# A change to a kernel

A Trainium2 kernel in raw Bass. Each change is traced through the code before it is run; then its result is given, and at the end why.

## The inputs

From the reference program:

~~~python
kernel_name = 'mk_sandwich_d1_jaxref_r4_cb061b'
_drawn_inputs = setup_inputs
def setup_inputs(seed: int=0):
    np.random.seed(seed)
    _w = jnp.asarray
    def _L0_attn_setup():
        import jax, jax.numpy as jnp
        import numpy as np
        import math
        DIM = 256
        HEADS = 16
        HEAD_DIM = DIM // HEADS
        B, N = (1, 1024)
        key = jax.random.key(seed)
        k1, k2, k3, k4 = jax.random.split(key, 4)
        content = jax.random.normal(k1, (B, N, DIM), dtype=jnp.float32)
        Wq = jnp.eye(DIM, dtype=jnp.float32) + 0.02 * jax.random.normal(k2, (DIM, DIM), dtype=jnp.float32)
        Wk = jnp.eye(DIM, dtype=jnp.float32) + 0.02 * jax.random.normal(k3, (DIM, DIM), dtype=jnp.float32)
        Wv = jnp.eye(DIM, dtype=jnp.float32) + 0.02 * jax.random.normal(k4, (DIM, DIM), dtype=jnp.float32)
        return {'content': content, 'Wq': Wq, 'Wk': Wk, 'Wv': Wv}
    _L0_attn_in = _L0_attn_setup()
    def _L0_ffn_setup():
        import jax, jax.numpy as jnp
        import numpy as np
        B, S, D = (4, 512, 256)
        E, K = (8, 2)
        DFF = 4 * D
        key = jax.random.key(seed)
        k1, k2, k3, k4 = jax.random.split(key, 4)
        x = jax.random.normal(k1, (B, S, D), dtype=jnp.float32)
        router_w = jax.random.normal(k2, (D, E), dtype=jnp.float32) * (1.0 / np.sqrt(D))
        w_fc = jax.random.normal(k3, (E, D, DFF), dtype=jnp.float32) * (1.0 / np.sqrt(D))
        w_proj = jax.random.normal(k4, (E, DFF, D), dtype=jnp.float32) * (1.0 / np.sqrt(DFF))
        return {'x': x, 'router_w': router_w, 'w_fc': w_fc, 'w_proj': w_proj}
    _L0_ffn_in = _L0_ffn_setup()
    _d = {'L0_attn_content': _L0_attn_in['content'], 'L0_attn_Wq': _L0_attn_in['Wq'], 'L0_attn_Wk': _L0_attn_in['Wk'], 'L0_attn_Wv': _L0_attn_in['Wv'], 'L0_ffn_router_w': _L0_ffn_in['router_w'], 'L0_ffn_w_fc': _L0_ffn_in['w_fc'], 'L0_ffn_w_proj': _L0_ffn_in['w_proj']}
    _x0 = _d['L0_attn_content']
    _d['L0_attn_content'] = jax.random.normal(jax.random.fold_in(jax.random.key(seed), 1), (4, 1024, 256), dtype=_x0.dtype)
    del _x0
    return _d
def setup_inputs(seed=0):
    import zlib
    import numpy as np
    out = dict(_drawn_inputs(seed))
    spreads = {}
    factors = {}
    for name, (base, spread) in spreads.items():
        noise = np.random.default_rng([zlib.crc32(name.encode()), seed]).standard_normal(out[name].shape)
        drawn = base * np.exp(spread * noise) if base else spread * noise
        out[name] = jnp.asarray(drawn.astype(out[name].dtype))
    for name, factor in factors.items():
        out[name] = (out[name] * factor).astype(out[name].dtype)
    return out
~~~

## The kernel

This version passes the check below. Parts that the changes do not touch are left out, as marked.

~~~python
import concourse.bass as bass
from concourse import mybir
from contextlib import ExitStack
def sandwich(nc, x_d, wq_d, wk_d, wv_d, router_d, wfc_d, wproj_d, out_d):
    F32, BF16, I32, U32 = mybir.dt.float32, mybir.dt.bfloat16, mybir.dt.int32, mybir.dt.uint32
    ACT = mybir.ActivationFunctionType
    ALU = mybir.AluOpType
    AX = mybir.AxisListType
    ds = bass.ds
    P = 128
    NB, N, D = x_d.shape
    H, DH = 16, D // 16
    KC = D // P
    QT = N // P
    NH = NB * H
    TT = NB * QT
    E, _, FF = wfc_d.shape
    FC = FF // P
    TOPK = 2
    NT = TT * TOPK + E - 1
    NTOK = NB * N
    CT = 512
    TPC = CT // P
    CPB = N // CT
    TERMS = 6
    SROWS = TERMS * DH
    Q_SCALE = DH ** -0.5
# ... lines 28 to 30 left out
    qk_d = nc.dram_tensor("qk_parts", [2, 3, NB * D, N], BF16, kind="Internal").ap()
# ... lines 32 to 34 left out
    x_t = x_d.rearrange("b (i p) d -> p (b i) d", p=P)
# ... lines 36 to 39 left out
    with ctx:
        def sb(name, shape, dt=F32):
            return ctx.enter_context(nc.sbuf_tensor(name, shape, dt))
        def sem(name):
            return ctx.enter_context(nc.semaphore(name))
        wfc = sb("wfc", [P, E * WSTEP])
        arena = sb("arena", [P, E * WSTEP])
        yx = sb("yx", [P, TT, D])
        x1 = sb("x1", [P, TT, D])
        KB = 256
        GH = 4
        NSL = 3
        VW = DH + 1
        GQK = GH * 2 * KB
        v_sb = arena[:, 0:NH * QT * DH]
        a0 = NH * QT * DH
        slots = [arena[:, a0:a0 + 2 * GQK], arena[:, a0 + 2 * GQK:a0 + 4 * GQK], wfc[:, 6 * WSTEP:8 * WSTEP]]
        assert a0 + 4 * GQK <= E * WSTEP and 2 * GQK == 2 * WSTEP
# ... lines 58 to 72 stand in the diff
                 for s in range(NET)]
        w0 += NET * GH * 512
        md_sb = [wfc[:, w0 + s * GH * P:w0 + (s + 1) * GH * P].rearrange("p (h q) -> p h q", h=GH) for s in range(NET)]
        w0 += NET * GH * P
        vh = [wfc[:, w0 + s * GH * QT * VW:w0 + (s + 1) * GH * QT * VW].rearrange("p (h i d) -> p h i d", h=GH, d=VW)
              for s in range(NSL)]
# ... lines 79 to 85 left out
        else:
            pa = sb("pa", [P, 32 * KB])[:, :]
            pb = sb("pb", [P, 16 * KB])[:, :]
        xc = [pa[:, s * TPC * D:(s + 1) * TPC * D].rearrange("p (t d) -> p t d", d=D) for s in range(2)]
        o = 2 * TPC * D
        xnT = [pa[:, o + s * KC * CT:o + (s + 1) * KC * CT].rearrange("p (k t) -> p k t", k=KC) for s in range(2)]
# ... lines 92 to 99 stand in the diff
        mv = sb("mv", [P, 2, TPC, 2])
        std = sb("std", [P, 2, TPC])
        rstd = sb("rstd", [P, 2, TPC])
# ... lines 103 to 113 left out
        identb = sb("identb", [P, P], BF16)
# ... lines 115 to 119 left out
        rt = sb("rt", [P, N])
# ... lines 121 to 133 left out
        ones = sb("ones", [P, P], BF16)
# ... lines 135 to 139 left out
        base = sb("base", [P, E])
        posf = sb("posf", [P, TOPK, TT])
        posd = sb("posd", [P, TOPK, TT])
        lof = sb("lof", [P, TOPK, TT])
# ... lines 144 to 157 stand in the diff
        tab = sb("tab", [1, NT], I32)
        x2T = sb("x2T", [P, KC, CT])
        tmp_e = rt[:, 448:512].rearrange("p (a b) -> p a b", a=E)
        x2T_f = x2T[:, :, :].rearrange("p k t -> p (k t)")
        tmp = x2T_f[:, 0:TOPK * TT * E].rearrange("p (j t e) -> p j t e", j=TOPK, e=E)
# ... lines 163 to 179 left out
        def bk(i):
            return ps[:, i, :]
        s_w = sem("s_w")
        s_ident = sem("s_ident")
        s_const = sem("s_const")
        s_ones = sem("s_ones")
        s_x = [sem("s_x0"), sem("s_x1")]
# ... lines 187 to 190 left out
        s_xt = sem("s_xt")
        s_bias = sem("s_bias")
        s_xtc = sem("s_xtc")
        s_qk = sem("s_qk")
        s_p1 = sem("s_p1")
# ... lines 196 to 202 stand in the diff
        s_ld = [sem(f"s_ld{i}") for i in range(NSL)]
        s_S = sem("s_S")
        s_max = sem("s_max")
# ... lines 206 to 215 left out
        s_poz = sem("s_poz")
# ... lines 217 to 230 left out
        s_add = sem("s_add")
        s_x2 = sem("s_x2")
        s_x2t = sem("s_x2t")
        s_x2e = sem("s_x2e")
        s_lg = sem("s_lg")
        s_r = sem("s_r")
# ... lines 237 to 243 left out
        s_lo1 = sem("s_lo1")
        s_x2w = [sem(f"s_x2w{i}") for i in range(TT // TPC)]
        s_bz = sem("s_bz")
# ... lines 247 to 256 stand in the diff
        s_gt = sem("s_gt")
        s_gw = sem("s_gw")
# ... lines 259 to 264 left out
        s_w1 = sem("s_w1")
# ... lines 266 to 282 left out
        NGR = NH // GH
        MROW = 96
        MR = 3 * QT
        assert SROWS == MROW and N == 1024 and NGR == 16 and QT == 8
        HQ = QT // 2
# ... lines 288 to 345 left out
        G = TT // TPC
        ORDER = (0, 1, 2, 3, 4, 5, 7, 6)
# ... lines 348 to 350 left out
        def x2_done(g):
            return 2 * (g + 1) if 2 * g + 1 < NPAIR else NPAIR + 1 + FOURS.index(g)
# ... lines 353 to 370 left out
        def tail(at, p, k):
            if not isinstance(p, int) or p < NGR:
                return []
            return [n for n, x in enumerate(at) if x == U * (p - NGR) + k]
        def x_bank(i, kc):
            return 0 if i < IN_TAIL or kc == 0 else 4
        LG0 = (TT + 1) * E
        def lg_at(i):
# ... lines 379 to 385 stand in the diff
                return
            eng.wait_ge(s, v)
        NC = NB * CPB
        UNIT0, PER = 3, 8
        PRO = PER * (NC - UNIT0)
        assert U < PRO <= U + LAG_B
# ... lines 392 to 394 left out
        def groups(eng, body):
            body(1, 1, range(PRO - U, U))
            for p in range(2, 2 * NSL):
                body(p, p % NSL)
            with eng.Fori(0, (NGR - 1 - 2 * NSL) // NSL) as r:
                for u in range(NSL):
# ... lines 401 to 406 stand in the diff
        def _(sp):
            for s in range(CPB):
# ... lines 409 to 444 stand in the diff
            sp.dma_start(router[:, :, 0:E], router_d.rearrange("(k p) e -> p k e", p=P)).then_inc(s_rw, 16)
            for c in range(3):
                n = (TT + 1) // 3
                sp.dma_start(ys_t[:, n * c:n * (c + 1), :], zero.unsqueeze(1).to_broadcast([P, n, D])).then_inc(s_ysz, 16)
            sp.dma_start(x2_d[NTOK:NTOK + P, 0:D], zero).then_inc(s_ysz, 16)
            sp.dma_start(x2_d[NTOK:NTOK + P, D:DG], zero[:, 0:2]).then_inc(s_ysz, 16)
            wfc_v = wfc_d.rearrange("e (k p) f -> p (e k) f", p=P)
            wfc_s = wfc[:, :].rearrange("p (c f) -> p c f", f=FF)
            def load_wfc(c):
                sp.dma_start(wfc_s[:, c:c + 1, :], wfc_v[:, c:c + 1, :]).then_inc(s_wfc, 16)
            with sp.Fori(0, (NGR - 1 - NSL) // NSL) as r:
                for u in range(NSL):
                    sp.wait_ge(s_ST, NCH * (NSL * r + (u + 1)))
                    load_group(NSL * r + (NSL + u), u)
            sp.wait_ge(s_ST, NCH * (NGR - NSL))
# ... lines 460 to 464 left out
            def store_x2(i):
                g = ORDER[i]
                sp.wait_ge(s_x2, x2_done(g))
                sp.dma_start(x2_t[:, g * TPC:(g + 1) * TPC, 0:D], yx[:, g * TPC:(g + 1) * TPC, :]).then_inc(s_x2w[i], 16)
            def store_gate(i):
                g = ORDER[i]
                sp.wait_ge(s_gt, i + 1)
                sp.dma_start(x2_t[:, g * TPC:(g + 1) * TPC, D:DG], gate[:, g * TPC:(g + 1) * TPC, :]).then_inc(s_gw, 16)
            for i in range(4):
                store_x2(i)
            sp.wait_ge(s_ST, NCH * (NGR - 2))
            for e in (6, 7):
                load_wproj(e)
            sp.wait_ge(s_vc, NGR)
# ... lines 479 to 481 left out
            sp.wait_ge(s_ST, NCH * (NGR - 1))
# ... lines 483 to 485 left out
            sp.wait_ge(s_pv, NBU * NGR)
            for c in range(4 * KC):
                load_wfc(c)
            sp.wait_ge(s_T4, 2 * NGR)
            for c in range(4 * KC, 6 * KC):
                load_wfc(c)
# ... lines 492 to 501 stand in the diff
                sp.dma_start(out_t[:, g * TPC:(g + 1) * TPC, :], x1[:, g * TPC:(g + 1) * TPC, :]).then_inc(s_x1o, 16)
            for s in range(2):
                sp.wait_ge(s_ys[s], 16 * ((NT + 1 - s) // 2))
            for q in range(TT // TPC):
                sp.dma_start(yv[:, q * TPC:(q + 1) * TPC, :], ys_t[:, q * TPC:(q + 1) * TPC, :]).then_inc(s_yl[q], 16)
            sp.wait_ge(s_out, 16 * TT // TPC)
        @block.gpsimd
        def _(pool):
            pool.memset(cst0[:, :], 0.0).then_inc(s_zero, 1)
            pool.memset(ident[:, :], 0.0).then_inc(s_const, 1)
            pool.wait_ge(s_const, 1)
            pool.affine_select(out=ident[:, :], in_=ident[:, :], compare_op=ALU.not_equal, fill=1.0,
                               base=0, pattern=[[-1, P]], channel_multiplier=1).then_inc(s_ident, 1)
            pool.memset(lower[:, :], 1.0).then_inc(s_const, 1)
            pool.memset(tle[:, :, :], float(P)).then_inc(s_const, 1)
            pool.memset(ones[:, :], 1.0).then_inc(s_const, 1)
            pool.memset(causal[:, :], 1.0).then_inc(s_const, 1)
            pool.memset(identb[:, :], 0.0).then_inc(s_const, 1)
            pool.memset(dmask[:, :], 0.0).then_inc(s_const, 1)
            pool.memset(zero8[:, :], 0.0).then_inc(s_const, 1)
            for u in range(NSL):
                pool.memset(vh[u], 1.0).then_inc(s_const, 1)
            pool.memset(vone[:, 0:DH], 0.0).then_inc(s_const, 1)
            pool.memset(vone[:, DH:VW], 1.0).then_inc(s_const, 1)
# ... lines 526 to 528 left out
            pool.iota(iota_l[:, :], [[1, P]], base=0, channel_multiplier=0,
                      allow_small_or_imprecise_dtypes=True).then_inc(s_zero, 1)
            pool.iota(pcol[:, :], [[0, 1]], base=0, channel_multiplier=1,
                      allow_small_or_imprecise_dtypes=True).then_inc(s_zero, 1)
            pool.iota(trash[:, :], [[0, 1]], base=NTOK + P, channel_multiplier=1,
# ... lines 534 to 541 stand in the diff
                      allow_small_or_imprecise_dtypes=True).then_inc(s_const, 1)
            pool.wait_ge(s_const, NCONST - 6)
            pool.affine_select(out=lower[:, :], in_=lower[:, :], compare_op=ALU.is_gt, fill=0.0,
                               base=0, pattern=[[1, P]], channel_multiplier=-1).then_inc(s_const, 1)
            pool.affine_select(out=causal[:, :], in_=causal[:, :], compare_op=ALU.is_ge, fill=0.0, base=0,
                               pattern=[[1, P]], channel_multiplier=-1).then_inc(s_const, 1)
            pool.affine_select(out=identb[:, :], in_=identb[:, :], compare_op=ALU.not_equal, fill=1.0,
                               base=0, pattern=[[-1, P]], channel_multiplier=1).then_inc(s_const, 1)
            for part in range(3):
                if part:
                    pool.wait_ge(s_const, NCONST - 3 + part)
                pool.affine_select(out=dmask[:, :], in_=dmask[:, :], compare_op=ALU.not_equal, fill=1.0,
                                   base=-MROW - QT * part, pattern=[[-1, QT]],
                                   channel_multiplier=1).then_inc(s_const, 1)
            pool.affine_select(out=tle[:, :, :], in_=tle[:, :, :], compare_op=ALU.is_ge, fill=0.0,
# ... lines 557 to 563 stand in the diff
                pool.wait_ge(s_vary, m + 1)
                pool.tensor_tensor(rstd[:, 0, 0:n], mv[:, 0, 0:n, 1], mhalf[:, 0:n], ALU.pow).then_inc(s_rsy, 1)
# ... lines 566 to 571 left out
            def body(p, u, units=range(U)):
                for k in units:
                    for hl, back in due(at_parts, k):
# ... lines 575 to 580 left out
                        pool.tensor_tensor(parts_[:, 0, :], nm, zero8[:, :], ALU.add).then_inc(s_sp, 1)
# ... lines 582 to 584 left out
                        pool.tensor_tensor(parts_[:, 1, :], mres[:, s, :], zero8[:, :], ALU.add).then_inc(s_sp, 1)
# ... lines 586 to 645 left out
            def scatter(t):
                pool.wait_ge(s_yo, t + 1)
                if t:
                    pool.wait_ge(s_ys[(t - 1) % 2], 16 * ((t - 1) // 2 + 1))
                pool.indirect_dma_start(out=ys_d, in_=yslot[t % 2], in_offset=None,
# ... lines 651 to 660 stand in the diff
            pool.wait_ge(s_ysz, 16 * 5)
            pool.wait_ge(s_tok, 1)
            for t in range(3):
                gather(t)
            for t in range(NT):
                if t + 3 < NT:
                    gather(t + 3)
                scatter(t)
            pool.wait_ge(s_x1o, 16 * G)
            for q in range(G):
                pool.wait_ge(s_ap, q + 1)
                pool.dma_start(out_t[:, q * TPC:(q + 1) * TPC, :], yv[:, q * TPC:(q + 1) * TPC, :],
                               accum_op=ALU.add).then_inc(s_out, 16)
        @block.scalar
        def _(act):
# ... lines 676 to 686 left out
            def copy_xn(n, s, kc):
                act.wait_ge(s_xt, KC * n + kc + 1)
                wait_pos(act, s_qk, 4 * (n - 1))
                nc.scalar.copy(xnT[s][:, kc, :], bk(6 + kc)).then_inc(s_xtc, 1)
# ... lines 691 to 701 stand in the diff
                    i = TPC * (c % CPB) + 2 * j + t
                    dst = v_sb.rearrange("p (b h i d) -> p b h i d", b=NB, h=H, i=QT)[:, c // CPB, :, i, :]
                    ins = nc.scalar.copy(dst, bk(6 + j)[:, t * D:(t + 1) * D].rearrange("p (h d) -> p h d", h=H))
                ins.then_inc(s_ve, 1)
            def exp_gate(i):
                g = ORDER[i]
# ... lines 708 to 710 left out
            def copy_x2(i, kc):
                act.wait_ge(s_x2t, KC * i + kc + 1)
                nc.scalar.copy(x2T[:, kc, :], bk(x_bank(i, kc))).then_inc(s_x2e, 1)
            def copy_l(i):
# ... lines 715 to 717 left out
                nc.scalar.copy(lgT[:, :], bk(0)[:, 0:P]).then_inc(s_lc, 1)
            def body(p, u, units=range(U)):
                for k in units:
# ... lines 721 to 734 left out
                    for c, back in due(at_chunk, k):
# ... lines 736 to 748 left out
                        nc.scalar.activation(et_sb[b % NET][:, hl, :], bk(ebank(c, g)), ACT.Exp).then_inc(s_expB, 1)
# ... lines 750 to 754 left out
            for c in range(NC):
                for pos in range(PER):
# ... lines 757 to 767 left out
                    elif pos == 3:
                        values(c, 1)
                    elif pos == 4:
                        if c + 1 < NC:
                            copy_xn(c + 1, (c + 1) % 2, 0)
                        part1(4 * c + 1)
# ... lines 774 to 779 stand in the diff
                        if c + 2 < NC:
                            root_c(c + 2, c % 2)
                        part0(4 * c + 3)
                        part1(4 * c + 2)
                    for p, k in early(c, pos):
# ... lines 785 to 789 left out
            for i in range(IN_TAIL, G):
                for kc in range(KC):
                    copy_x2(i, kc)
                copy_l(i)
# ... lines 794 to 800 stand in the diff
            def mix(t, s):
                for hf in range(2):
                    act.wait_ge(s_fc, 2 * t + hf + 1)
                    wait_pos(act, s_pr, t - 1)
                    nc.scalar.activation(hidT[s][:, 4 * hf:4 * hf + 4, :],
                                         bk(1 + hf).rearrange("p (c t) -> p c t", c=4), ACT.Gelu).then_inc(s_ge, 1)
# ... lines 807 to 830 left out
        def _(pe):
# ... lines 832 to 843 left out
            def keys(n):
# ... lines 845 to 848 left out
                ty, cg = divmod(g, KC)
# ... lines 850 to 862 left out
            def chunk(p, u, c, back):
# ... lines 864 to 870 left out
                if is_corner(c):
                    hl, i = divmod(c // 4, HQ)
                    nc.tensor.matmul(bk(ebank(c, g)), qs[v][0:MROW + MR, hl, i * P:(i + 1) * P],
                                     ks[v][0:MROW + MR, hl, 512:1024], start=True, stop=True).then_inc(s_ST, 1)
# ... lines 875 to 882 left out
            def pieces(p, u, k):
                for n, back in due(at_piece, k):
                    if not live(p, back):
                        continue
# ... lines 887 to 892 stand in the diff
                        j = HALVES.index(hf)
                        wait_pos(pe, s_norm, 2 * (g - 1) + (j + 1))
                        pe.wait_ge(s_mtc, min(GH * g + M_BEFORE_PV[j], NH) if isinstance(g, int) else
# ... lines 896 to 910 left out
            def turn_x(i, kc):
                if i == 0 and kc == 0:
                    pe.wait_ge(s_max, QT * NH)
                pe.wait_ge(s_x2, x2_done(ORDER[i]))
# ... lines 915 to 918 left out
                else:
                    pe.wait_ge(s_expB, NCH * NGR)
# ... lines 921 to 925 left out
                ins.then_inc(s_x2t, 1)
# ... lines 927 to 935 left out
            def turn_back(i):
# ... lines 937 to 939 left out
                    pe.wait_ge(s_rp, CRP * (i - 1) + 1)
                pe.wait_ge(s_lc, i + 1)
# ... lines 942 to 947 stand in the diff
                wait_pos(pe, s_rp, CRP * (g - 1) + 1 if g else 0)
                nc.tensor.matmul(rank[:, g * TPC:(g + 1) * TPC, :], lower[:, :], oh_bf[:, g * TPC:(g + 1) * TPC, :],
                                 start=False, stop=False, skip_group_check=True)
                for t in range(g * TPC, (g + 1) * TPC):
                    ins = nc.tensor.matmul(rank[:, t + 1:TT + 1, :], ones[:, :],
# ... lines 953 to 955 left out
            def body(p, u, units=range(U)):
                for k in units:
# ... lines 958 to 977 left out
                    if live(p, 0):
                        hl, i = divmod(k, QT)
                        if k == 0:
                            pe.wait_ge(s_ld[u], 16 * 2 * TERMS * ((p - u) // NSL + 1) if isinstance(p, int) else
                                       (16 * 2 * TERMS // NSL) * (p + (NSL - u)))
                        wait_pos(pe, s_max, U * p + k - 1)
                        for hf in range(2):
                            ins = nc.tensor.matmul(bk(2 * (k % 2) + hf), qs[u][0:SROWS, hl, i * P:(i + 1) * P],
                                                   ks[u][0:SROWS, hl, hf * 512:(hf + 1) * 512], start=True, stop=True)
                        ins.then_inc(s_S, 1)
                    for hl, back in due(at_m, k):
# ... lines 989 to 994 stand in the diff
                        wait_pos(pe, s_norm, 2 * past + (M_HALF[hl] + 1) if not isinstance(p, int) or past >= 0 else 0)
                        nc.tensor.matmul(bk(turn_bank(hl, p - back))[MROW:MROW + MR, 0:P],
                                         mparts[:, hl % 2].rearrange("p s i -> p (s i)"), identb[:, :],
                                         start=True, stop=True).then_inc(s_mtp, 1)
                    for c, back in todo[1:]:
                        chunk(p, u, c, back)
# ... lines 1001 to 1007 stand in the diff
                        keys(4 * c + pos // 2)
                    elif pos in (1, 3):
                        values(c, pos // 2)
                    elif pos in (6, 7):
                        keys(4 * c + pos - 4)
                    elif c + 1 < NC:
                        turn(c + 1, (c + 1) % 2, pos - 4)
# ... lines 1015 to 1042 stand in the diff
                wait_pos(pe, s_me, t)
                for kc in range(KC):
                    ins = nc.tensor.transpose(bk(0)[:, kc * P:(kc + 1) * P], xslot[s][:, kc * P:(kc + 1) * P],
# ... lines 1046 to 1089 left out
        def _(dve):
            def ln_stats(src, s, n, s_chain, chain0, s_out_):
# ... lines 1092 to 1098 left out
                nc.vector.tensor_scalar(mv[:, s, 0:n, 1], mv[:, s, 0:n, 1], EPS, None, ALU.add).then_inc(s_out_, 1)
            CH = 2 * TPC + 1
            def stats_c(n, s, have):
                dve.wait_ge(s_x[s], have)
                ln_stats([xc[s][:, t, :] for t in range(TPC)], s, TPC, s_bn, CH * n, s_var)
            def bias_c(n, s):
                dve.wait_ge(s_std, n + 1)
                nc.vector.reciprocal(rstd[:, s, :], std[:, s, :]).then_inc(s_bn, 1)
                dve.wait_ge(s_bn, CH * (n + 1))
                nc.vector.scalar_tensor_tensor(out=negm[:, s, :], in0=mv[:, s, :, 0], scalar=-1.0, in1=rstd[:, s, :],
                                               op0=ALU.mult, op1=ALU.mult).then_inc(s_bias, 1)
            def rest(n):
                g = n % 4
# ... lines 1112 to 1118 stand in the diff
                g, n, (bank, c0) = ORDER[i], CRT * i, lg_at(i)
                tiles = ds(g * TPC, TPC)
                dve.wait_ge(s_lg, i + 1)
                nc.vector.tensor_copy(lg, bk(bank)[:, c0:c0 + TE].rearrange("p (t e) -> p t e", e=E)).then_inc(s_rt, 1)
# ... lines 1123 to 1132 left out
                nc.vector.tensor_tensor(gtmp[:, tiles], top[:, :, 1], top[:, :, 0], ALU.subtract).then_inc(s_d2, 1)
                dve.wait_ge(s_rt, n + 3)
                nc.vector.tensor_copy(choice, topi[:, :, 0:TOPK]).then_inc(s_rt, 1)
                dve.wait_ge(s_rt, n + 4)
                for j in range(TOPK):
                    ins = nc.vector.tensor_tensor(oh[:, j, tiles, :],
# ... lines 1139 to 1142 left out
                nc.vector.tensor_tensor(oh_bf[:, i * TPC:(i + 1) * TPC, :], oh[:, 0, tiles, :], oh[:, 1, tiles, :],
                                        ALU.add).then_inc(s_oh, 1)
            def place(i):
                g, n = ORDER[i], CRP * i
                tiles = ds(g * TPC, TPC)
                dve.wait_ge(s_rank, i + 1)
                for j in range(TOPK):
                    ins = nc.vector.tensor_tensor(slot_j[:, j], oh[:, j, tiles, :], rank[:, i * TPC:(i + 1) * TPC, :], ALU.mult)
# ... lines 1151 to 1156 left out
                nc.vector.tensor_copy(loi[:, 0, :, :], posf[:, :, tiles]).then_inc(s_lo, 1)
# ... lines 1158 to 1160 left out
                nc.vector.tensor_copy(lof[:, :, tiles], loi[:, 1, :, :]).then_inc(s_lo, 1)
                if i == 0:
                    dve.wait_ge(s_zero, NZERO)
# ... lines 1164 to 1171 stand in the diff
                nc.vector.tensor_scalar(gsum[:, :], e, 1.0, None, ALU.add).then_inc(s_gate, 1)
                dve.wait_ge(s_gate, 2 * i + 1)
                nc.vector.reciprocal(gate[:, tiles, 0], gsum[:, :]).then_inc(s_gate, 1)
                dve.wait_ge(s_gate, 2 * i + 2)
                nc.vector.scalar_tensor_tensor(out=gate[:, tiles, 1], in0=e, scalar=-1.0, in1=gate[:, tiles, 0],
                                               op0=ALU.add, op1=ALU.mult).then_inc(s_gt, 1)
# ... lines 1178 to 1183 left out
            def var_y(c0, n):
# ... lines 1185 to 1189 left out
                nc.vector.tensor_scalar(mv[:, 0, 0:n, 1], mv[:, 0, 0:n, 1], EPS, None, ALU.add).then_inc(s_vary, 1)
# ... lines 1191 to 1197 left out
            def add(t, j):
# ... lines 1199 to 1257 left out
            def body(p, u, units=range(U)):
                for k in units:
# ... lines 1260 to 1287 left out
                    for j, back in due(at_poc, k):
# ... lines 1289 to 1293 left out
                        nc.vector.tensor_copy(po_sb[:, hf * 512:(hf + 1) * 512], bk(6 + hf)).then_inc(s_poc, 1)
                    for j, back in due(at_norm, k):
# ... lines 1296 to 1301 left out
                        if hf == 0:
                            dve.wait_ge(s_expB, NCH * (g + 1))
                            nc.vector.tensor_tensor(den_t[:, :, :], o4[:, :, :, DH],
                                                    den_u[:, v].rearrange("p h i -> p i h"), ALU.add).then_inc(s_dt, 1)
                            dve.wait_ge(s_dt, g + 1)
                        nc.vector.reciprocal(rden[:, sl, :], den_t[:, :, :] if hf == 0 else o4[:, :, :, DH])\
                          .then_inc(s_rc, 1)
                        dve.wait_ge(s_rc, 2 * g + (j + 1))
                        hh, bb = (GH * g) % H, (GH * g) // H
                        dst = yx[:, ds(bb * QT + HQ * hf, HQ), ds(hh * DH, GH * DH)]
# ... lines 1312 to 1319 stand in the diff
            dve.wait_ge(s_const, NCONST)
            for c in range(NC):
                for pos in range(PER):
                    if pos == 0:
                        if c + 1 < NC:
                            bias_c(c + 1, (c + 1) % 2)
                        if c:
# ... lines 1327 to 1332 stand in the diff
                    elif pos == 7:
                        rest(4 * c + 2)
                    for p, k in early(c, pos):
                        body(p, p % NSL, (k,))
            rest(4 * NC - 1)
            dve.wait_ge(s_ve, 2 * NC)
            dve.wait_ge(s_mtc, GH)
            nc.vector.memset(ps[:, 6:8, :], 0.0).then_inc(s_poz, 1)
# ... lines 1341 to 1351 left out
            def link(ins):
                n_r[0] += 1
                ins.then_inc(s_r, 1)
                dve.wait_ge(s_r, n_r[0])
            dve.wait_ge(s_rank, G)
# ... lines 1357 to 1366 left out
            for j in range(TOPK):
                ins = nc.vector.tensor_tensor(tmp[:, j], oh[:, j], base[:, :].unsqueeze(1).to_broadcast([P, TT, E]),
                                              ALU.mult)
            nc.vector.tensor_tensor(posf[:, :, :], posf[:, :, :], lof[:, :, :], ALU.subtract)
            link(ins)
            for j in range(TOPK):
# ... lines 1373 to 1416 stand in the diff
                nc.vector.tensor_copy(w1[s], wfc[:, ds(off, WSTEP)]).then_inc(s_w1, 1)
            def copy_x(t, s):
                dve.wait_ge(s_mt, t + 1)
                nc.vector.scalar_tensor_tensor(out=gsel[:, ds(t, 1)], in0=xslot[s][:, D + 1:D + 2],
                                               scalar=jsel[:, ds(t, 1)], in1=xslot[s][:, D:D + 1],
                                               op0=ALU.mult, op1=ALU.add).then_inc(s_gs, 1)
# ... lines 1423 to 1425 left out
            def copy_y(t, s):
                dve.wait_ge(s_pr, t + 1)
                if not isinstance(t, int) or t >= 2:
                    dve.wait_ge(s_ys[s], 16 * (t // 2) if isinstance(t, int) else 8 * t - 8 * s)
                dve.wait_ge(s_gs, t + 1)
# ... lines 1431 to 1443 stand in the diff
            mix(2, 0)
            NL3 = (NT - 4) // 2
            with dve.Fori(0, NL3) as q:
# ... lines 1447 to 1451 left out
            def spread(q):
# ... lines 1453 to 1460 left out
                nc.vector.tensor_scalar(mv[:, q % 2, :, 1], mv[:, q % 2, :, 1], EPS, None, ALU.add).then_inc(s_var3, 1)
            def scales(q):
                dve.wait_ge(s_std3, q + 1)
                wait_pos(dve, s_ap, q - 1)
                nc.vector.reciprocal(rstd[:, q % 2, :], std[:, q % 2, :]).then_inc(s_rs3, 1)
                dve.wait_ge(s_rs3, 2 * q + 1)
                nc.vector.scalar_tensor_tensor(out=negm[:, q % 2, :], in0=mv[:, q % 2, :, 0], scalar=-1.0,
                                               in1=rstd[:, q % 2, :], op0=ALU.mult, op1=ALU.mult).then_inc(s_rs3, 1)
# ... lines 1469 to 1494 left out
~~~

## The check

Each version is built for the chip and then run in the instruction-level simulator with its race detector on. The run must end, and the outputs must be finite and agree with the reference within bounds. A version can fail by a data race, a semaphore race, a deadlock, NaN or inf, wrong values, a read of memory that it has not written, or a refusal by the build. The simulator fills memory that was never written with NaN and refuses most reads of bytes that still belong to an earlier tile. The race detector takes semaphore waits and drains, with what follows from them, as order. Queue order serves between TensorE's matmuls and transposes, except in the row-tile case below; on another engine it does not order a compute instruction's write after an earlier compute instruction's read, whatever the distance. It also counts as data races, when nothing orders them, two engines on one PSUM bank and 32-partition quadrant, reads included; two matmuls from different row tiles of one tiling mode into one bank and quadrant; and two Pool instructions in which different Q7 cores both read or both write the same 16 partitions, the cores being counted from each operand's start partition. A wait on an engine's compute instruction covers its earlier compute instructions. Most reads of SBUF or PSUM bytes last written under another tensor's name are refused, padding included.

## Change 1, to the kernel above

~~~diff
--- before.py
+++ after.py
@@ -58,15 +58,14 @@
         qs = [sl[:, 0:GQK].bitcast(BF16).rearrange("p (h n) -> p h n", h=GH) for sl in slots]
         ks = [sl[:, GQK:2 * GQK].bitcast(BF16).rearrange("p (h n) -> p h n", h=GH) for sl in slots]
         NPR = TOPK * TT
-        PCE, HSL = 16, 2
-        HW3 = PCE * 3 * NT // 2
+        PCE, HSL = 8, 3
+        HW3 = PCE * 2 * NT // 2
         yx_b = yx[:, :, :].rearrange("p t d -> p (t d)").bitcast(BF16)
         LO1 = TOPK * TT * P
         lo1 = yx_b[:, 0:LO1].rearrange("p (i j t l) -> p i j t l", i=TT // TPC, j=TOPK, l=P)
-        hi1 = [yx_b[:, LO1 + 2 * s * HW3:LO1 + 2 * (s + 1) * HW3].rearrange("p (v c n) -> p v c n", v=3, c=NT)
+        hi1 = [yx_b[:, LO1 + 2 * s * HW3:LO1 + 2 * (s + 1) * HW3].rearrange("p (n v c) -> p n v c", v=2, c=NT)
                for s in range(HSL)]
-        iota_cn = yx_b[:, LO1 + 2 * HSL * HW3:LO1 + 2 * HSL * HW3 + NT * PCE].rearrange("p (c n) -> p c n", c=NT)
-        assert LO1 + 2 * HSL * HW3 + NT * PCE <= 2 * TT * D and NPR % PCE == 0
+        assert LO1 + 2 * HSL * HW3 <= 2 * 6 * TPC * D and NPR % PCE == 0
         NET = 3
         w0 = 0
         et_sb = [wfc[:, w0 + s * GH * 512:w0 + (s + 1) * GH * 512].rearrange("p (h q) -> p h q", h=GH)
@@ -92,8 +91,8 @@
         o += 2 * KC * CT
         wqkv = pa[:, o:o + 3 * KC * D].rearrange("p (w k d) -> p w k d", w=3, k=KC)
         parts = [pb[:, g * 3 * KB:(g + 1) * 3 * KB].bitcast(BF16).rearrange("p (s t) -> p s t", s=3)
-                 for g in range(4)]
-        o = 12 * KB
+                 for g in range(8)]
+        o = 24 * KB
         resid = [pb[:, o + s * CT:o + (s + 1) * CT] for s in range(2)]
         ident = sb("ident", [P, P])
         stats = sb("stats", [P, 2, TPC, 6])
@@ -144,14 +143,13 @@
         iota_l = sb("iota_l", [P, P])
         loi = sb("loi", [P, 2, TOPK, TPC], I32)
         iota_c = sb("iota_c", [P, NT])
-        vtab = sb("vtab", [P, TOPK, TT], BF16)
         pcol = sb("pcol", [P, 1])
         trash = sb("trash", [P, 1])
         zero = rt[:, 256:512]
         lgT = rt[:, 256:384]
         gsel = rt[:, 768:768 + NT]
         jsel = rt[:, 896:896 + NT]
-        colf = rt[:, 0:TOPK * TT // 2].bitcast(BF16).rearrange("p (j t) -> p j t", j=TOPK)
+        colf = rt[:, 0:TOPK * TT].rearrange("p (j t) -> p j t", j=TOPK)
         tok = rt[:, 512:512 + NT].bitcast(I32)
         df, dpad = rt[:, 256:256 + NT], rt[:, 384:384 + NT]
         tabf = sb("tabf", [1, NT])
@@ -196,7 +194,7 @@
         s_res = sem("s_res")
         s_p2 = sem("s_p2")
         s_p3 = sem("s_p3")
-        s_st = [sem(f"s_st{g}") for g in range(4)]
+        s_st = [sem(f"s_st{g}") for g in range(8)]
         s_v = sem("s_v")
         s_ve = sem("s_ve")
         s_wfc = sem("s_wfc")
@@ -247,10 +245,8 @@
         s_rw = sem("s_rw")
         s_lt = sem("s_lt")
         s_lc = sem("s_lc")
-        s_cn = sem("s_cn")
         s_hi = sem("s_hi")
         s_hip = sem("s_hip")
-        s_hiv = sem("s_hiv")
         s_inv = sem("s_inv")
         s_tok = sem("s_tok")
         s_gs = sem("s_gs")
@@ -379,7 +375,7 @@
             return (3, LG0 + TE * i) if i < G - 1 else (5, 0)
         assert LG0 + TE * (G - 1) <= 512
         CRT, CRP = 5, 2
-        NCONST = 23
+        NCONST = 22
         NZERO = 7
         def wait_pos(eng, s, v):
             if isinstance(v, int) and v <= 0:
@@ -401,6 +397,13 @@
                     body(NSL * r + (2 * NSL + u), u)
             for p in range(NGR - 1, NGR + 2):
                 body(p, p % NSL)
+        Q_TERMS, K_TERMS = (0, 1, 2, 0, 1, 0), (0, 0, 0, 1, 1, 2)
+        def load_side(eng, g, u, ty):
+            dst, terms = ((qs[u], Q_TERMS), (ks[u], K_TERMS))[ty]
+            for r, part in enumerate(terms):
+                eng.dma_start(dst[r * DH:(r + 1) * DH, :, :],
+                              qk_d[ty, part, ds(g * (GH * DH), GH * DH), :].rearrange("(h d) n -> d h n", d=DH))\
+                   .then_inc(s_ld[u], 16)
         def turn_bank(hl, g):
             return 7 if isinstance(g, int) and g == 0 else 6 + HALVES[M_HALF[hl]]
         @block.sync
@@ -409,36 +412,33 @@
                 sp.dma_start(xc[s], x_t[:, s * TPC:(s + 1) * TPC, :]).then_inc(s_x[s], 16)
             for w, src in enumerate((wq_d, wk_d, wv_d)):
                 sp.dma_start(wqkv[:, w], src.rearrange("(k p) d -> p k d", p=P)).then_inc(s_w, 16)
-            def store_parts(c):
+            def store_parts(c, g):
                 b, cc = divmod(c, CPB)
+                sp.wait_ge(s_p3, 4 * c + g + 1)
+                ty, cg = divmod(g, KC)
+                sp.dma_start(qk_d[ty, :, b * D + cg * P:b * D + (cg + 1) * P, cc * CT:(cc + 1) * CT]
+                             .rearrange("s r t -> r s t"), parts[(4 * c + g) % 8]).then_inc(s_st[(4 * c + g) % 8], 16)
+            def load_chunk(c):
+                sp.wait_ge(s_xt, KC * (c - 1))
+                sp.dma_start(xc[c % 2], x_t[:, c * TPC:(c + 1) * TPC, :]).then_inc(s_x[c % 2], 16)
+            def load_group(g, u):
+                for ty in range(2):
+                    load_side(sp, g, u, ty)
+            assert NGR // NB >= NSL
+            load_chunk(2)
+            for c in range(NC):
                 for g in range(4):
-                    sp.wait_ge(s_p3, 4 * c + g + 1)
-                    ty, cg = divmod(g, KC)
-                    sp.dma_start(qk_d[ty, :, b * D + cg * P:b * D + (cg + 1) * P, cc * CT:(cc + 1) * CT]
-                                 .rearrange("s r t -> r s t"), parts[g]).then_inc(s_st[g], 16)
-            def load_next(c):
-                sp.wait_ge(s_xt, KC * (c + 1))
-                sp.dma_start(xc[c % 2], x_t[:, (c + 2) * TPC:(c + 3) * TPC, :]).then_inc(s_x[c % 2], 16)
-            Q_TERMS, K_TERMS = (0, 1, 2, 0, 1, 0), (0, 0, 0, 1, 1, 2)
-            def load_group(g, u):
-                for ty, (dst, terms) in enumerate(((qs[u], Q_TERMS), (ks[u], K_TERMS))):
-                    for r, part in enumerate(terms):
-                        sp.dma_start(dst[r * DH:(r + 1) * DH, :, :],
-                                     qk_d[ty, part, ds(g * (GH * DH), GH * DH), :].rearrange("(h d) n -> d h n", d=DH))\
-                          .then_inc(s_ld[u], 16)
-            assert NGR // NB >= NSL
-            for c in range(NC):
-                if c + 2 < NC:
-                    load_next(c)
-                store_parts(c)
+                    if g == 2 and c + 3 < NC:
+                        load_chunk(c + 3)
+                    store_parts(c, g)
                 if c == CPB - 1:
-                    sp.wait_ge(s_ones, NSL)
-                    for g in range(4):
-                        sp.wait_ge(s_st[g], 16 * CPB)
-                if c >= CPB - 1 and (c - CPB + 1) % 2 == 0 and (c - CPB + 1) // 2 < NSL:
-                    load_group((c - CPB + 1) // 2, (c - CPB + 1) // 2)
-            for g in range(4):
-                sp.wait_ge(s_st[g], 16 * NB * CPB)
+                    for n in (0, 1, 4, 5):
+                        sp.wait_ge(s_st[n], 16)
+                    load_side(sp, 0, 0, 0)
+                elif c in (3, 5):
+                    load_group((c - 1) // 2, (c - 1) // 2)
+            for n in range(8):
+                sp.wait_ge(s_st[n], 16 * NC // 2)
             sp.wait_ge(s_ve, 2 * NB * CPB)
             sp.dma_start(x1[:, :, :], x_t).then_inc(s_xin, 16)
             sp.wait_ge(s_zero, NZERO)
@@ -492,10 +492,8 @@
             store_x2(6)
             for e in (4, 5):
                 load_wproj(e)
-            for i in range(6):
-                store_gate(i)
             store_x2(7)
-            for i in range(6, G):
+            for i in range(G):
                 store_gate(i)
             for g in range(TT // TPC):
                 sp.wait_ge(s_add, x2_done(g))
@@ -534,8 +532,6 @@
                       allow_small_or_imprecise_dtypes=True).then_inc(s_zero, 1)
             pool.iota(iota_e[:, :], [[1, E]], base=0, channel_multiplier=0,
                       allow_small_or_imprecise_dtypes=True).then_inc(s_const, 1)
-            pool.iota(vtab[:, :, :], [[1, NPR]], base=1, channel_multiplier=0,
-                      allow_small_or_imprecise_dtypes=True).then_inc(s_const, 1)
             pool.iota(thr[:, :], [[P, TT]], base=0, channel_multiplier=0,
                       allow_small_or_imprecise_dtypes=True).then_inc(s_const, 1)
             pool.iota(iota_c[:, :], [[P, NT]], base=0, channel_multiplier=0,
@@ -557,7 +553,7 @@
                                base=0, pattern=[[1, E], [-1, E]], channel_multiplier=0).then_inc(s_const, 1)
             def split(n):
                 pool.wait_ge(s_p2, n + 1)
-                pool.tensor_tensor(parts[n % 4][:, 2, :], resid[n % 2], parts[n % 4][:, 1, :],
+                pool.tensor_tensor(parts[n % 8][:, 2, :], resid[n % 2], parts[n % 8][:, 1, :],
                                    ALU.subtract).then_inc(s_p3, 1)
             pool.wait_ge(s_const, NCONST)
             def root_y(m, n):
@@ -651,10 +647,6 @@
                                         out_offset=bass.IndirectOffsetOnAxis(ap=tok[:, t:t + 1], axis=0),
                                         compute_op=ALU.add)\
                     .then_inc(s_ys[t % 2], 16)
-            pool.wait_ge(s_x2w[ORDER.index(G - 1)], 16)
-            pool.wait_ge(s_x2t, KC * (ORDER.index(G - 1) + 1))
-            pool.iota(iota_cn, [[P, NT], [0, PCE]], base=0, channel_multiplier=0,
-                      allow_small_or_imprecise_dtypes=True).then_inc(s_cn, 1)
             for i in range(G):
                 pool.wait_ge(s_x2w[i], 16)
             pool.wait_ge(s_gw, 16 * G)
@@ -691,11 +683,11 @@
             def part0(n):
                 g = n % 4
                 act.wait_ge(s_qk, n + 1)
-                wait_pos(act, s_st[g], 16 * (n // 4))
-                nc.scalar.mul(parts[g][:, 0, :], bk(4 + g % 2), Q_SCALE if g < KC else 1.0).then_inc(s_p1, 1)
+                wait_pos(act, s_st[n % 8], 16 * (n // 8))
+                nc.scalar.mul(parts[n % 8][:, 0, :], bk(4 + g % 2), Q_SCALE if g < KC else 1.0).then_inc(s_p1, 1)
             def part1(n):
                 act.wait_ge(s_res, n + 1)
-                nc.scalar.copy(parts[n % 4][:, 1, :], resid[n % 2]).then_inc(s_p2, 1)
+                nc.scalar.copy(parts[n % 8][:, 1, :], resid[n % 2]).then_inc(s_p2, 1)
             def values(c, j):
                 act.wait_ge(s_v, 2 * c + j + 1)
                 for t in range(2):
@@ -774,6 +766,10 @@
                     elif pos == 5:
                         if c + 1 < NC:
                             copy_xn(c + 1, (c + 1) % 2, 1)
+                        if c == CPB:
+                            for n in (2, 3, 6, 7):
+                                act.wait_ge(s_st[n], 16)
+                            load_side(act, 0, 0, 1)
                     elif pos == 6:
                         part0(4 * c + 2)
                     else:
@@ -794,7 +790,7 @@
                 exp_gate(i)
             for q in range(NPR // PCE):
                 act.wait_ge(s_hi, q + 1)
-                nc.scalar.activation(hi1[q % HSL][:, 0], hi1[q % HSL][:, 2], ACT.Copy,
+                nc.scalar.activation(hi1[q % HSL][:, :, 0, :], hi1[q % HSL][:, :, 1, :], ACT.Copy,
                                      scale=pcol[:, 0:1]).then_inc(s_hip, 1)
             act.wait_ge(s_warm, 2)
             nc.scalar.activation(warm[:, 1:2], cst0[:, 0:1], ACT.Gelu).then_inc(s_warm, 1)
@@ -887,6 +883,8 @@
                     b, piece = divmod(n, NPC)
                     g, v, (i, hf) = p - back, (u - back) % NSL, BURSTS[b]
                     et, out = et_sb[b % NET], bk(6 + hf)
+                    if isinstance(g, int) and g == 0 and n == 0:
+                        pe.wait_ge(s_poz, 1)
                     if b == 0 and piece == 0:
                         pe.wait_ge(s_vc, g + 1)
                     if i == 0 and piece == 0:
@@ -942,6 +940,9 @@
                 nc.tensor.matmul(bk(bank)[:, c0:c0 + TE], lgT[:, :],
                                  ident[:, :].rearrange("p (t w) -> p t w", w=32)[:, :, 0:E],
                                  start=(bank != 3), stop=True, skip_group_check=True).then_inc(s_lg, 1)
+            def keep_clock(n):
+                for _ in range(n):
+                    nc.tensor.matmul(bk(1), ones[:, :], identb[:, :].unsqueeze(1).to_broadcast([P, 4, P]), start=True, stop=True)
             rank = bk(3)[:, 0:(TT + 1) * E].rearrange("p (t e) -> p t e", e=E)
             def count(g):
                 pe.wait_ge(s_oh, g + 1)
@@ -989,6 +990,8 @@
                         if not live(p, back):
                             continue
                         h = GH * (p - back) + hl
+                        if isinstance(p, int) and h == GH:
+                            pe.wait_ge(s_poz, 1)
                         pe.wait_ge(s_sp, 4 * h + 4)
                         turned[0] += 1
                         past = p - M_AFTER_NORM[hl]
@@ -1001,7 +1004,6 @@
             for kc in range(KC):
                 turn(0, 0, kc)
             pe.wait_ge(s_const, NCONST)
-            pe.wait_ge(s_ones, NSL)
             for c in range(NC):
                 for pos in range(PER):
                     if pos in (0, 2):
@@ -1015,28 +1017,33 @@
                     for p, k in early(c, pos):
                         body(p, p % NSL, (k,))
             pe.wait_ge(s_res, 4 * NC)
-            pe.wait_ge(s_poz, 1)
+            pe.wait_ge(s_ones, NSL)
             groups(pe, body)
             pe.wait_ge(s_expB, NCH * NGR)
             pe.wait_ge(s_norm, 2 * NGR)
             for i in range(IN_TAIL, G):
+                if i == G - 1:
+                    pe.wait_ge(s_add, x2_done(ORDER[i]))
+                    keep_clock(12)
                 for kc in range(KC):
                     turn_x(i, kc)
                 logits(i)
                 turn_back(i)
                 count(i)
+            pe.wait_ge(s_r, 3)
+            keep_clock(10)
             for q in range(NPR // PCE):
                 if q == 0:
                     pe.wait_ge(s_lo1, G)
                 pe.wait_ge(s_hip, q + 1)
-                pe.wait_ge(s_hiv, q + 1)
                 for n in range(PCE):
                     j, tt = divmod(q * PCE + n, TT)
                     ins = nc.tensor.matmul(bk(7)[:, 0:2 * NT], lo1[:, ORDER.index(tt // TPC), j, tt % TPC, :],
-                                           hi1[q % HSL][:, 0:2, :, n],
+                                           hi1[q % HSL][:, n, :, :].rearrange("p v c -> p (v c)"),
                                            start=(q == 0 and n == 0), stop=(q * PCE + n == NPR - 1),
                                            skip_group_check=True)
                 ins.then_inc(s_inv, 1)
+            keep_clock(24)
             pe.wait_ge(s_tab, 1)
             def transpose_x(t, s):
                 pe.wait_ge(s_xs[s], 16 * (t // 2 + 1) if isinstance(t, int) else t * 8 + 8 * (2 - s))
@@ -1112,7 +1119,7 @@
                 dve.wait_ge(s_p1, n + 1)
                 wait_pos(dve, s_p3, n - 1)
                 nc.vector.scalar_tensor_tensor(out=resid[g % 2], in0=bk(4 + g % 2),
-                                               scalar=Q_SCALE if g < KC else 1.0, in1=parts[g][:, 0, :],
+                                               scalar=Q_SCALE if g < KC else 1.0, in1=parts[n % 8][:, 0, :],
                                                op0=ALU.mult, op1=ALU.subtract).then_inc(s_res, 1)
             rank = bk(3)[:, 0:(TT + 1) * E].rearrange("p (t e) -> p t e", e=E)
             def choose(i):
@@ -1164,8 +1171,10 @@
                 dve.wait_ge(s_x2w[i // 2], 16)
                 dve.wait_ge(s_lo, 3 * i + 3)
                 for j in range(TOPK):
-                    ins = nc.vector.tensor_tensor(lo1[:, i, j, :, :], lof[:, j, tiles].unsqueeze(2).to_broadcast([P, TPC, P]),
-                                                  iota_l[:, :].unsqueeze(1).to_broadcast([P, TPC, P]), ALU.is_equal)
+                    for t in range(TPC):
+                        n = g * TPC + t
+                        ins = nc.vector.tensor_scalar(lo1[:, i, j, t, :], iota_l[:, :], lof[:, j, n:n + 1],
+                                                      float(1 + j * TT + n), ALU.is_equal, ALU.mult)
                 ins.then_inc(s_lo1, 1)
                 e = gtmp[:, tiles]
                 dve.wait_ge(s_ex2, i + 1)
@@ -1312,8 +1321,6 @@
                         nc.vector.tensor_tensor(dst.rearrange("p i (h d) -> p i h d", h=GH), o4[:, :, :, 0:DH],
                                                 rden[:, sl, :].unsqueeze(3).to_broadcast([P, HQ, GH, DH]),
                                                 ALU.mult).then_inc(s_norm, 1)
-            for u in range(NSL):
-                nc.vector.memset(ks[u][MROW:MROW + MR], 1.0).then_inc(s_ones, 1)
             stats_c(0, 0, 16)
             bias_c(0, 0)
             stats_c(1, 1, 16)
@@ -1327,6 +1334,9 @@
                             rest(4 * c - 1)
                     elif pos in (1, 3):
                         rest(4 * c + pos // 2)
+                    elif pos == 5:
+                        if c < NSL:
+                            nc.vector.memset(ks[c][MROW:MROW + MR], 1.0).then_inc(s_ones, 1)
                     elif pos == 6:
                         if c + 2 < NC:
                             stats_c(c + 2, c % 2, 16 * ((c + 2) // 2 + 1))
@@ -1373,44 +1383,35 @@
                 ins = nc.vector.tensor_reduce(posd[:, j, :], tmp[:, j], AX.X, ALU.add)
             link(ins)
             link(nc.vector.tensor_tensor(colf[:, :, :], posd[:, :, :], posf[:, :, :], ALU.add))
-            colf_n = rt[:, 0:TOPK * TT // 2].bitcast(BF16)
-            vtab_n = vtab[:, :, :].rearrange("p j t -> p (j t)")
+            colf_n = rt[:, 0:TOPK * TT]
             def hot(q):
-                if q < HSL:
-                    for i in ((4, 5), (6, 7))[q]:
+                if q == 0:
+                    for i in (4, 5):
                         dve.wait_ge(s_x2w[i], 16)
-                if q == 0:
-                    dve.wait_ge(s_cn, 1)
                 wait_pos(dve, s_inv, q - HSL + 1)
-                nc.vector.tensor_tensor(hi1[q % HSL][:, 2],
-                                        colf_n[:, q * PCE:(q + 1) * PCE].unsqueeze(1).to_broadcast([P, NT, PCE]),
-                                        iota_cn, ALU.is_equal).then_inc(s_hi, 1)
-            def hot_v(q):
-                dve.wait_ge(s_hi, q + 1)
-                nc.vector.tensor_tensor(hi1[q % HSL][:, 1], hi1[q % HSL][:, 2],
-                                        vtab_n[:, q * PCE:(q + 1) * PCE].unsqueeze(1).to_broadcast([P, NT, PCE]),
-                                        ALU.mult).then_inc(s_hiv, 1)
-            for q in range(HSL):
+                nc.vector.tensor_tensor(hi1[q % HSL][:, :, 1, :],
+                                        colf_n[:, q * PCE:(q + 1) * PCE].unsqueeze(2).to_broadcast([P, PCE, NT]),
+                                        iota_c[:, :].unsqueeze(1).to_broadcast([P, PCE, NT]),
+                                        ALU.is_equal).then_inc(s_hi, 1)
+            for q in range(NPR // PCE):
                 hot(q)
-            for q in range(HSL):
-                hot_v(q)
+            inv_p, inv_v = bk(7)[:, 0:NT], bk(7)[:, NT:2 * NT]
+            dve.wait_ge(s_inv, NPR // PCE)
+            link(nc.vector.tensor_scalar(dpad, inv_v, 1.0, None, ALU.max))
+            nc.vector.tensor_scalar(df, inv_v, float(P), 0.25 - P, ALU.mult, ALU.add)
+            link(nc.vector.reciprocal(dpad, dpad))
+            link(nc.vector.tensor_tensor(dpad, inv_p, dpad, ALU.mult))
+            link(nc.vector.tensor_tensor(df, df, dpad, ALU.add))
+            link(nc.vector.tensor_scalar(jsel, df, float(NTOK), None, ALU.is_ge))
+            nc.vector.tensor_scalar(dpad, df, 0.0, trash[:, 0:1], ALU.is_lt, ALU.mult)
+            link(nc.vector.scalar_tensor_tensor(out=df, in0=jsel, scalar=float(-NTOK), in1=df,
+                                                op0=ALU.mult, op1=ALU.add))
+            nc.vector.tensor_tensor(tok[:, :], df, dpad, ALU.add).then_inc(s_tok, 1)
             link(nc.vector.tensor_tensor(tmp_n[:, :, :], endt[0:1, :].unsqueeze(1).to_broadcast([1, NT, E]),
                                          iota_c[0:1, :].unsqueeze(2).to_broadcast([1, NT, E]), ALU.is_le))
-            for q in range(HSL, NPR // PCE):
-                hot(q)
-                hot_v(q)
             link(nc.vector.tensor_reduce(tabf[:, :], tmp_n[:, :, :], AX.X, ALU.add))
             link(nc.vector.tensor_scalar(tabf[:, :], tabf[:, :], float(E - 1), float(WSTEP), ALU.min, ALU.mult))
             nc.vector.tensor_copy(tab[:, :], tabf[:, :]).then_inc(s_tab, 1)
-            inv_p, inv_v = bk(7)[:, 0:NT], bk(7)[:, NT:2 * NT]
-            dve.wait_ge(s_inv, NPR // PCE)
-            link(nc.vector.tensor_scalar(df, inv_v, float(P), float(-P), ALU.mult, ALU.add))
-            link(nc.vector.tensor_tensor(df, df, inv_p, ALU.add))
-            link(nc.vector.tensor_scalar(jsel, df, float(NTOK), None, ALU.is_ge))
-            link(nc.vector.scalar_tensor_tensor(out=df, in0=jsel, scalar=float(-NTOK), in1=df,
-                                                op0=ALU.mult, op1=ALU.add))
-            link(nc.vector.tensor_scalar(dpad, df, 0.0, trash[:, 0:1], ALU.is_lt, ALU.mult))
-            nc.vector.tensor_tensor(tok[:, :], df, dpad, ALU.add).then_inc(s_tok, 1)
             def copy_w(t, s):
                 wait_pos(dve, s_fc, 2 * t - 2)
                 off = dve.value_load(tab[0:1, ds(t, 1)], min_val=0, max_val=(E - 1) * WSTEP)
@@ -1431,13 +1432,17 @@
                 nc.vector.tensor_scalar(yslot[s], bk(5 + s)[:, 0:D], gsel[:, ds(t, 1)], None, ALU.mult).then_inc(s_yo, 1)
             def mix(t, s):
                 if not isinstance(t, int) or t < NT - 1:
+                    if not isinstance(t, int) or t:
+                        copy_w(t + 1, 1 - s)
                     copy_x(t + 1, 1 - s)
-                    copy_w(t + 1, 1 - s)
                 if not isinstance(t, int) or t >= 1:
                     copy_y(t - 1, 1 - s)
             dve.wait_ge(s_tab, 1)
             dve.wait_ge(s_wfc, 16 * E * KC)
             copy_w(0, 0)
+            for i in (6, 7):
+                dve.wait_ge(s_x2w[i], 16)
+            copy_w(1, 1)
             copy_x(0, 0)
             mix(0, 0)
             mix(1, 1)
~~~

### Trace

1. Hunks in order.
   - Inversion constants: `PCE, HSL = 8, 3`; `hi1` becomes [p, n, v, c] in `yx_b`; `iota_cn` goes.
   - `parts` grows to 8 slots in `pb`, `resid` moves to 24*KB, `s_st` becomes 8 semaphores.
   - `vtab`, `s_cn` and `s_hiv` go; `colf` becomes fp32; NCONST drops to 22.
   - `load_side` is added, SP's chunk loop is reordered, and Act loads group 0's K side.
   - Gate stores follow `store_x2(7)`. Pool loses two iotas. Act's hi1 scaling is re-indexed.
   - PE: `s_poz` and `s_ones` waits move, `keep_clock` writes bank 1, the inversion matmul is re-indexed.
   - DVE: `lo1` carries the weight 1+j*TT+n, the `ks` memsets move to pos 5, the df/dpad/jsel/tok chain is rewritten, and `copy_w(1,1)` moves earlier.

2. Sizes. NT=71, so HW3 = 8*2*71/2 = 568 and a slot is 1136 bf16 = 8*2*71. LO1 = 8192, and 8192+3408 = 11600 <= 12288. One x2 chunk is 2048 bf16, so `hi1` lies in chunks 4 and 5. `hot(0)` waits for `s_x2w[4]` and `s_x2w[5]`, and ORDER[4], ORDER[5] are 4, 5. This closes.

3. `parts` needs 8*768 = 6144 words and `resid` 1024, together 7168. The printed `else` gives `pb` 16*KB = 4096 words, but the other branch and its condition are left out. Which branch runs cannot be told, so nothing is concluded.

4. Stores and loads. Chunk 0 uses slots 0-3 and chunk 1 slots 4-7. `part0(8)` waits `s_st[0]` >= 16. At the end of c=1, SP waits for slots 0, 1, 4, 5, which are the Q parts of batch 0. Act waits for 2, 3, 6, 7 (the K parts) at c=2 pos 5, before its own `part0(10)` at pos 6, so no second store can meet that wait. Does `load_group(1)` at c=3 see K stored? SP has waited `s_p3` >= 16, which needs `part0` of n=8..15, each of which waited for the first store in its slot. Ordered. `s_ld[0]` totals 6+6 DMAs = 192, and PE waits for 16*12. The sum is reached only when both queues finish.

5. `load_chunk(c)` waits `s_xt` >= KC*(c-1), the turns of chunk c-2, the previous user of slot c%2. At c=0, g=2, it waits for 4, which PE's turn(1) supplies at pos 4 and 5 without needing a store. At c=4 it loads chunk 7 on 12. No cycle.

6. Constants: one `s_const` increment (vtab) is removed and NCONST falls by one. The mid wait NCONST-6 falls likewise with the count before it. The `ks` memsets write rows 96-119, while loads write rows 0-95. Score matmuls read rows 0-95. Corner chunks read rows up to 119; `assert U < PRO <= U + LAG_B` suggests that they follow the prologue, where PE now waits `s_ones`. Closed as far as printed.

7. `s_poz`: DVE's memset of banks 6 and 7 waits `s_mtc` >= 4. PE's wait precedes h == GH = 4, after the four group-0 transposes into bank 7, and also precedes the first piece. PE supplies what DVE needs before it waits. No cycle shows.

8. `keep_clock` writes all 512 columns of bank 1. Score reads are covered by `s_max` at the tail's start or earlier, and exp reads by `s_expB`. The later fc matmuls follow on the same queue. The bank of `logits` is in left-out lines; no finding is taken from it. `s_r` >= 3 comes from DVE links after `s_rank`, which PE has already fed.

9. Inversion values. `lo1` holds v = 1+j*32+tile, at most 64; `hi1` holds the one-hot and p*one-hot. Then inv_v = v and inv_p = p*v, at most 8128, exact in fp32 accumulation. df = 128v - 127.75 + p, and the 0.25 absorbs reciprocal error under either rounding. An empty slot gives inv_v = 0, dpad = 1, df = -127.75, and trash (4224+p) gives 4096.25+p, a padding row. Values are right. PE waits only `s_hip`, but Act waited `s_hi` first, so both halves are covered. For q=3, `s_inv` >= 1 frees slot 0.

10. The new chain, instruction by instruction. `link(ins)` increments `s_r` and makes DVE wait for it afterwards.
   - dpad = max: linked. df = mult/add: no wait, but the linked reciprocal after it covers it.
   - dpad = inv_p*dpad, df += dpad, jsel = is_ge: each linked.
   - `nc.vector.tensor_scalar(dpad, df, 0.0, trash[:, 0:1], ALU.is_lt, ALU.mult)`: reads df, with no increment and no wait.
   - `link(nc.vector.scalar_tensor_tensor(out=df, in0=jsel, ..., in1=df, ...))`: writes df.

   Does anything order that write after the read of df by the instruction in front? The last wait before both is the one for jsel. The wait for this `link` comes after the write has been issued. No drain stands between them. Both touch rt[:, 256:327] on all partitions.

11. Can queue order serve? The check states that, outside TensorE, queue order does not order a write after an earlier read, whatever the distance. The Trainium skill's VectorE page also says that the pipeline flush between ops is not a data-visibility fence. The removed chain linked the df update before dpad was computed, so it had no such pair. The pair is therefore unordered on every schedule. The reverse dependence, tok reading dpad, is safe because the later link covers both.

12. Remaining places: the table arithmetic after tok is linked. `copy_w(1,1)` waits for `s_x2w[6]` and `s_x2w[7]`; where `w1` lies is left out. `s_w1` still counts in order t=0, 1. `mix(0)` skips the second copy_w(1), so counts agree.

13. Weighing. The arithmetic, the store/load ordering and the moved waits close as far as printed; `pb`'s size rests on a left-out branch. The certain fault is the write of df by `scalar_tensor_tensor` right behind the unwaited `tensor_scalar` that reads df on DVE. The forecast is a data race reported there, though the numbers would probably be right.

Verdict before the run: it fails with a data race (chance of passing: 12 in 100).

### Result

The version passed the check. It also gave the right result on a Trainium2 chip.

## Why change 1 passed

A near version failed with a data race:

~~~text
RaceCondition: Single-core race (core 0)
WRITE(yx) without proper synchronization with prior op READ(yx) that updates s_x2w6 to 16, but this WRITE only waited on s_x2w6 >= 0. The prior op is SDMA packets on HWDGE queue of SP (qSPDynamicHW) engines 0,1,2,3,4,5,6,7,8,9,10,11,12,13,14,15 (#264 on engine 0).
Prior Instruction I-377 :  SP DMACopy wait:S[s_x2]>=12 out=[dt.float32@expert_in_set+924672:[[258, 128], [33024, 4], [1, 256]]] in=[dt.float32@yx_set+7168:[[8192, 128], [256, 4], [1, 256]]] queue=qSPDynamicHW mode=Copy oob_is_err=True cce_op=AluOpType.bypass single_packet=False ant_dge_precooked=True  update:S[s_x2w6]+=16
[cut]
~~~

From that version to this one:

~~~diff
--- before.py
+++ after.py
@@ -1441,4 +1441,6 @@
             dve.wait_ge(s_wfc, 16 * E * KC)
             copy_w(0, 0)
+            for i in (6, 7):
+                dve.wait_ge(s_x2w[i], 16)
             copy_w(1, 1)
             copy_x(0, 0)
~~~

The easiest break is the hoisted `copy_w(1, 1)`. It fills `w1[1]` before the first `copy_x`. In the old order `copy_x(0, 0)` and `copy_x(1, 1)` came first. Each waits on `s_mt`, and Pool starts its gathers only after `pool.wait_ge(s_x2w[i], 16)` for all eight stores, so that protection was indirect. The old `hot(1)` also waited on DVE for `s_x2w[6]` and `s_x2w[7]` directly, and the change drops that wait.

The new place needs its own wait:

`for i in (6, 7): dve.wait_ge(s_x2w[i], 16)`

The near version lacks only these two lines. Its message names an SP copy, queued as I-377, that reads `yx_set+7168`. That is 28 tiles of 256, so group 7 = `ORDER[6]`, counted on `s_x2w6`. A later WRITE of yx had waited only for `s_x2w6 >= 0`. The writer is cut from the message; it is likely `copy_w(1, 1)`, since the added wait stands directly before it and removes the fault. `dve.wait_ge(s_tab, 1)` and `s_wfc` say nothing about that store, and `hot(0)` waits only for stores 4 and 5.

The deciding rule is the check's: only semaphore waits and drains, with what follows from them, order a compute instruction's write after a DMA's read. The Trainium skill agrees that a DMA is complete only at its full increment of 16.

The inversion also holds: `df` is 128(v-1)+p+0.25, and empty slots land in padding rows.

The trace in hindsight. Step 13 went wrong; step 10 only reads the code and stands. It took `nc.vector.tensor_scalar(dpad, df, 0.0, trash[:, 0:1], ALU.is_lt, ALU.mult)`, followed by the `scalar_tensor_tensor` that writes `df`, as a certain race. The pair is as described and the printed lines put no wait between the two. The run passed all the same; neither the run nor the message says why. Step 11 also stretched the Trainium skill: its warning about the flush concerns a read after a write on VectorE, and it does not say that a later write overtakes an earlier read. The "certain fault" of step 13 therefore went beyond what the skill supports, and the run did not bear it out.

Step 12 met the real risk, quoted the wait and left it open. The loop before `copy_w(1, 1)` waits for precisely the stores that `hot` no longer waits for, which showed what it protects. The arithmetic of step 9 recounts correctly.

To carry over. When a copy is hoisted above an instruction whose wait indirectly covered a DMA still reading the target buffer, or an earlier wait on that DMA is dropped, look for a direct wait on that DMA's full count before the copy's new place. The skill's VectorE read-after-write warning does not cover an in-place write after a read; for that the check's rule holds, that queue order does not order the write.
